# A change to a kernel

A Trainium2 kernel in Tile for eight cores. Each change is traced through the code before it is run; then its result is given, and at the end why.

## The inputs

From the reference program:

~~~python
kernel_name = 'mk_prb_d1_jaxref_r8_7be27f'
_drawn_inputs = setup_float32
def setup_float32(seed: int=0):
    np.random.seed(seed)
    _w = jnp.asarray
    def _L0_attn_setup():
        import jax, jax.numpy as jnp
        import numpy as np
        N, L, D_IN, H, HD, D_OUT = (4, 256, 128, 16, 64, 128)
        DIM = H * HD
        key = jax.random.key(0)
        ks = jax.random.split(key, 5)
        s_in = 1.0 / np.sqrt(D_IN)
        s_d = 1.0 / np.sqrt(DIM)
        return {'data': jax.random.normal(ks[0], (N, L, D_IN), jnp.float32), 'W_qkv': jax.random.uniform(ks[1], (D_IN, 3 * DIM), jnp.float32, -s_in, s_in), 'b_qkv': jax.random.uniform(ks[2], (3 * DIM,), jnp.float32, -s_in, s_in), 'W_out': jax.random.uniform(ks[3], (DIM, D_OUT), jnp.float32, -s_d, s_d), 'b_out': jax.random.uniform(ks[4], (D_OUT,), jnp.float32, -s_d, s_d)}
    _L0_attn_in = _L0_attn_setup()
    def _L0_ffn_setup():
        import jax, jax.numpy as jnp
        import numpy as np
        from jax import lax
        T, B, I, M, O = (32, 64, 128, 128, 128)
        def _xavier(key, shape):
            fan_out, fan_in = shape
            limit = float(np.sqrt(6.0 / (fan_in + fan_out)))
            return jax.random.uniform(key, shape, jnp.float32, -limit, limit)
        key = jax.random.key(0)
        ks = jax.random.split(key, 9)
        x = jax.random.normal(ks[0], (T, B, I), jnp.float32)
        return {'x': x, 'wf': _xavier(ks[1], (M, I)), 'uf': _xavier(ks[2], (M, M)), 'bf': jnp.zeros((M,), jnp.float32), 'wi': _xavier(ks[3], (M, I)), 'ui': _xavier(ks[4], (M, M)), 'bi': jnp.zeros((M,), jnp.float32), 'wc': _xavier(ks[5], (M, I)), 'uc': _xavier(ks[6], (M, M)), 'bc': jnp.zeros((M,), jnp.float32), 'wo': _xavier(ks[7], (O, I)), 'uo': _xavier(ks[8], (O, M)), 'bo': jnp.zeros((O,), jnp.float32), 'in_c': jnp.zeros((M,), jnp.float32)}
    _L0_ffn_in = _L0_ffn_setup()
    _d = {'L0_attn_data': _L0_attn_in['data'], 'L0_attn_W_qkv': _L0_attn_in['W_qkv'], 'L0_attn_b_qkv': _L0_attn_in['b_qkv'], 'L0_attn_W_out': _L0_attn_in['W_out'], 'L0_attn_b_out': _L0_attn_in['b_out'], 'L0_ffn_wf': _L0_ffn_in['wf'], 'L0_ffn_uf': _L0_ffn_in['uf'], 'L0_ffn_bf': _L0_ffn_in['bf'], 'L0_ffn_wi': _L0_ffn_in['wi'], 'L0_ffn_ui': _L0_ffn_in['ui'], 'L0_ffn_bi': _L0_ffn_in['bi'], 'L0_ffn_wc': _L0_ffn_in['wc'], 'L0_ffn_uc': _L0_ffn_in['uc'], 'L0_ffn_bc': _L0_ffn_in['bc'], 'L0_ffn_wo': _L0_ffn_in['wo'], 'L0_ffn_uo': _L0_ffn_in['uo'], 'L0_ffn_bo': _L0_ffn_in['bo'], 'L0_ffn_in_c': _L0_ffn_in['in_c']}
    _x0 = _d['L0_attn_data']
    _d['L0_attn_data'] = jax.random.normal(jax.random.fold_in(jax.random.key(0), 1), (8, 512, 128), dtype=_x0.dtype)
    del _x0
    return _d
def setup_float32(seed=0):
    import zlib
    import numpy as np
    out = dict(_drawn_inputs(seed))
    spreads = {'L0_ffn_bf': (0.0, 0.736),
     'L0_ffn_bi': (0.0, 0.698),
     'L0_ffn_bc': (0.0, 0.1),
     'L0_ffn_bo': (0.0, 0.1),
     'L0_ffn_in_c': (0.0, 0.8)}
    factors = {'L0_attn_W_qkv': 3.775, 'L0_attn_b_out': 3.666}
    for name, (base, spread) in spreads.items():
        noise = np.random.default_rng([zlib.crc32(name.encode()), seed]).standard_normal(out[name].shape)
        drawn = base * np.exp(spread * noise) if base else spread * noise
        out[name] = jnp.asarray(drawn.astype(out[name].dtype))
    for name, factor in factors.items():
        out[name] = (out[name] * factor).astype(out[name].dtype)
    return out
def setup_inputs():
    return {k: jnp.asarray(v).astype(jnp.bfloat16) for k, v in setup_float32(0).items()}
~~~

## The kernel

This version passes the check below.

~~~python
from contextlib import ExitStack
import concourse.bass as bass
from concourse import mybir
from concourse.masks import make_identity
from concourse.replica_groups import get_cc_xor_peer_info
AF = mybir.ActivationFunctionType
ALU = mybir.AluOpType
BF = mybir.dt.bfloat16
F32 = mybir.dt.float32
ET = mybir.EngineType
PSUM = bass.MemoryType.PSUM
ALL8 = [list(range(8))]
RL_MIN, RL_MAX = 2.0**-60, 2.0**60
N_RL = 15 * 4 + 2 * 128
NP = 8
def input_shard_spec():
    return {"L0_attn_data": (("core_a", "core_b", "hbm"), None, None)}
def kernel(tc, ins, outs):
    nc = tc.nc
    full = lambda h: h[tuple(slice(None) for _ in h.shape)]
    ins = {k: full(v) for k, v in ins.items()}
    out = full(outs[0])
    with ExitStack() as es:
        cp = es.enter_context(tc.tile_pool(name="const", bufs=1))
        wp = es.enter_context(tc.tile_pool(name="work", bufs=2))
        ppool = es.enter_context(tc.tile_pool(name="pp", bufs=4))
        ps_s = es.enter_context(tc.tile_pool(name="ps_s", bufs=2, space=PSUM))
        ps_y = es.enter_context(tc.tile_pool(name="ps_y", bufs=1, space=PSUM))
        ps_m = es.enter_context(tc.tile_pool(name="ps_m", bufs=3, space=PSUM))
        xl = cp.tile([128, 8, 64], BF, name="xl")
        call = cp.tile([128, 8, 64], BF, name="call")
        y_all = [cp.tile([128 if j == 0 else 64, 8, 2, 128], BF, name=f"yall{j}") for j in range(3)]
        ok_all = cp.tile([128, 8, 1], F32, name="ok_all")
        y_redo = cp.tile([128, 8, 512], BF, name="y_redo")
        cc = es.enter_context(
            tc.collective(
                replica_groups=ALL8,
                shared_outs=[xl[:], call[:]] + [y[:] for y in y_all] + [ok_all[:], y_redo[:]],
                sems=7,
            )
        )
        es.enter_context(
            tc.manual_schedule(engines={ET.PE, ET.Activation, ET.DVE, ET.Pool, ET.SP})
        )
        x_sb = cp.tile([128, 4, 128], BF, name="x_sb")
        x_hi = cp.tile([128, 2, 128], BF, name="x_hi")
        w_sb = cp.tile([128, 3072], BF, name="w_sb")
        wout = cp.tile([128, NP, 128], BF, name="wout")
        brow = cp.tile([128, 128], BF, name="brow")
        ffw = cp.tile([128, 8, 128], BF, name="ffw")
        bo_b = cp.tile([128, 128], BF, name="bo_b")
        bout_b = cp.tile([128, 128], BF, name="bout_b")
        ident = cp.tile([128, 128], BF, name="ident")
        zz = cp.tile([128, 512], BF, name="zz")
        V = cp.tile([128, 4, 16, 65], BF, name="V")
        eps = cp.tile([128, 1], F32, name="eps")
        W = ins["L0_attn_W_qkv"]
        w3 = w_sb[:].rearrange("p (k c) -> p k c", k=3)
        W3 = W.rearrange("p (k c) -> p k c", k=3)
        gate_names = ["wf", "wc", "wi", "wo", "uf", "uc", "ui", "uo"]
        nc.sync.dma_start(x_sb[:], ins["L0_attn_data"].flatten().rearrange("(p t d) -> p t d", p=128, t=4))
        nc.sync.dma_start(w3[:, :, 0:256], W3[:, :, 0:256])
        nc.scalar.preload_act_table(AF.Sqrt)
        nc.vector.memset(zz[:], 0.0)
        nc.vector.memset(brow[:], 0.0)
        nc.vector.memset(eps[:], 1e-5)
        make_identity(nc, ident[:])
        nc.sync.dma_start(brow[0:24, :], ins["L0_attn_b_qkv"].rearrange("(r c) -> r c", r=24))
        for j, n in enumerate(["in_c", "bf", "bc", "bi"]):
            nc.sync.dma_start(brow[24 + j : 25 + j, :], ins["L0_ffn_" + n].rearrange("(r c) -> r c", r=1))
        for j in (0, 1, 2, 4, 5):
            nc.gpsimd.dma_start(ffw[:, j, :], ins["L0_ffn_" + gate_names[j]])
        nc.gpsimd.memset(V[:, :, :, 64:65], 1.0)
        for j in (3, 6, 7):
            nc.sync.dma_start(ffw[:, j, :], ins["L0_ffn_" + gate_names[j]])
        for k in (2, 1, 0):
            nc.sync.dma_start(w3[:, k, 256:1024], W3[:, k, 256:1024])
        xf = ins["L0_attn_data"].flatten().rearrange("(b p f d) -> f p b d", b=2, p=64, f=4)
        for a in range(2):
            nc.sync.dma_start(x_hi[a * 64 : a * 64 + 64], xf[2 + a])
        for dst, n in ((bo_b, "L0_ffn_bo"), (bout_b, "L0_attn_b_out")):
            nc.sync.dma_start(dst[:], ins[n].rearrange("(r c) -> r c", r=1).to_broadcast([128, 128]))
        wq = lambda hp: w_sb[:, hp * 128 : hp * 128 + 128]
        wk = lambda hp: w_sb[:, 1024 + hp * 128 : 1024 + hp * 128 + 128]
        wv = lambda hp: w_sb[:, 2048 + hp * 128 : 2048 + hp * 128 + 128]
        mm = nc.tensor.matmul
        yac = ps_y.tile([128, 4, 128], F32, name="yac")
        def warm(n, cols=512):
            for j in range(n):
                mm(yac[:].rearrange("p a b -> p (a b)")[:, 0:cols], zz[:, 0:128], zz[:, 0:cols],
                   start=True, stop=True, skip_group_check=True)
        stats = cp.tile([128, 4, 6], F32, name="stats")
        mv = cp.tile([128, 4, 2], F32, name="mv")
        rstd = cp.tile([128, 4], F32, name="rstd")
        sd = cp.tile([128, 4], F32, name="sd")
        xn = cp.tile([128, 4, 128], BF, name="xn")
        xnT = cp.tile([128, 512], BF, name="xnT")
        def ln_stats(h):
            for t in (2 * h, 2 * h + 1):
                nc.vector.bn_stats(stats[:, t, :], x_sb[:, t, :])
            for t in (2 * h, 2 * h + 1):
                nc.vector.bn_aggr(mv[:, t, :], stats[:, t, :])
            sl = slice(2 * h, 2 * h + 2)
            nc.scalar.activation(sd[:, sl], mv[:, sl, 1], AF.Sqrt, bias=eps[:])
        def ln_apply(h):
            sl = slice(2 * h, 2 * h + 2)
            nc.vector.reciprocal(rstd[:, sl], sd[:, sl])
            for t in (2 * h, 2 * h + 1):
                nc.vector.tensor_scalar(
                    xn[:, t, :], x_sb[:, t, :], mv[:, t, 0:1], rstd[:, t : t + 1],
                    op0=ALU.subtract, op1=ALU.mult,
                )
        def ln_transpose(h):
            pt = ps_m.tile([128, 2, 128], BF, name="pt", tag="m")
            for j in range(2):
                nc.tensor.transpose(pt[:, j, :], xn[:, 2 * h + j, :], ident[:])
            return pt
        bcol = cp.tile([128, 28], F32, name="bcol")
        KT_all = cp.tile([128, NP, 512], BF, name="kt")
        QT_all = cp.tile([128, NP, 512], BF, name="qt")
        KT = [KT_all[:, hp, :] for hp in range(NP)]
        QT = [QT_all[:, hp, :] for hp in range(NP)]
        def proj_k(hp):
            ps = ps_m.tile([128, 512], F32, name="pk", tag="m")
            mm(ps[:], wk(hp), xnT[:], start=True, stop=True)
            nc.vector.tensor_scalar(KT[hp], ps[:], bcol[:, 8 + hp : 9 + hp], None, op0=ALU.add)
        def proj_q(hp):
            ps = ps_m.tile([128, 512], F32, name="pq", tag="m")
            mm(ps[:], wq(hp), xnT[:], start=True, stop=True)
            nc.vector.tensor_scalar(QT[hp], ps[:], bcol[:, hp : hp + 1], None, op0=ALU.add)
        def proj_q_half(h):
            def run(hp):
                cols = slice(h * 256, h * 256 + 256)
                ps = ps_m.tile([128, 256], F32, name="pqh", tag="m")
                mm(ps[:], wq(hp), xnT[:, cols], start=True, stop=True)
                nc.vector.tensor_scalar(QT[hp][:, cols], ps[:], bcol[:, hp : hp + 1], None, op0=ALU.add)
            return run
        def proj_v(hp):
            ps = ps_m.tile([128, 4, 128], F32, name="pvv", tag="m")
            for t in range(4):
                mm(ps[:, t, :], xnT[:, t * 128 : (t + 1) * 128], wv(hp), start=t == 0, stop=t == 3, skip_group_check=True)
            nc.vector.tensor_copy(
                V[:, :, 2 * hp : 2 * hp + 2, 0:64], ps[:].rearrange("p t (h d) -> p t h d", h=2)
            )
        ffT = cp.tile([128, 8, 128], BF, name="ffT")
        def lstm_weights(half):
            p = ps_m.tile([128, 4, 128], BF, name="pw", tag="m")
            for j in range(4):
                nc.tensor.transpose(p[:, j, :], ffw[:, half * 4 + j, :], ident[:])
            nc.vector.tensor_scalar(
                ffT[:, half * 4 : half * 4 + 4 : 2, :], p[:, 0:4:2, :], 0.5, None, op0=ALU.mult
            )
            nc.vector.tensor_copy(ffT[:, half * 4 + 1 : half * 4 + 4 : 2, :], p[:, 1:4:2, :])
        st = [cp.tile([128, 4, 64], F32, name=f"st{i}") for i in range(2)]
        cbf = [cp.tile([128, 64], BF, name=f"cbf{i}") for i in range(2)]
        def lstm_fold():
            nc.gpsimd.tensor_tensor(
                ffw[:, 0:3, 1:128], ffw[:, 0:3, 1:128], ffw[:, 0:3, 0:1].to_broadcast([128, 3, 127]), op=ALU.subtract
            )
            nc.gpsimd.tensor_copy(ffw[:, 0:3, 0], bcol[:, 25:28])
        def lstm_init():
            nc.gpsimd.memset(xl[0:1], 1.0)
            nc.gpsimd.tensor_copy(st[0][:, 0, :], bcol[:, 24:25].to_broadcast([128, 64]))
            nc.gpsimd.tensor_copy(cbf[0][:], bcol[:, 24:25].to_broadcast([128, 64]))
            nc.gpsimd.tensor_copy(bv7[:], bcol[:, 23:24].to_broadcast([128, 128]))
        def lstm_gates(n):
            g = ps_m.tile([128, 3, 64], F32, name="g", tag="m")
            for j in range(3):
                mm(g[:, j, :], ffT[:, j, :], xl[:, n, :], start=j == 0, stop=False, skip_group_check=True)
            return g
        def lstm_gates_c(n, g):
            for j in range(3):
                mm(g[:, j, :], ffT[:, 4 + j, :], cbf[n % 2][:], start=False, stop=j == 2, skip_group_check=True)
        def lstm_rest(n, g):
            s, s2 = st[n % 2], st[(n + 1) % 2]
            nc.scalar.activation(s[:, 1:4, :], g[:], AF.Tanh)
            nc.gpsimd.tensor_scalar(s[:, 1::2, :], s[:, 1::2, :], 0.5, 0.5, op0=ALU.mult, op1=ALU.add)
            m = wp.tile([128, 2, 64], F32, name="m")
            nc.gpsimd.tensor_tensor(m[:], s[:, 0::2, :], s[:, 1::2, :], op=ALU.mult)
            nc.gpsimd.tensor_tensor(cbf[(n + 1) % 2][:], m[:, 0, :], m[:, 1, :], op=ALU.add)
            if n < 7:
                nc.gpsimd.tensor_tensor(s2[:, 0, :], m[:, 0, :], m[:, 1, :], op=ALU.add)
        hz = cp.tile([128, 4, 128], F32, name="hz")
        xh = cp.tile([128, 4, 128], F32, name="xh")
        def c_exchange():
            inc = cc.remote_dma_broadcast_einops(
                call[:], cbf[0][:], remote_sem=cc.sems[1], repeat="R p f -> S p R f"
            )
            cc.wait_inc(cc.sems[1], inc, acquire=[call[:]])
        def x_bias():
            for h, x in enumerate((x_sb[:, 0:2], x_hi[:])):
                nc.gpsimd.tensor_tensor(
                    xh[:, 2 * h : 2 * h + 2], x, bout_b[:].unsqueeze(1).to_broadcast([128, 2, 128]), op=ALU.add
                )
        def h_out():
            ps = ps_m.tile([128, 4, 128], F32, name="hps", tag="m")
            cf = call[:].rearrange("p r f -> p (r f)")
            for t in range(4):
                cols = slice(t * 128, t * 128 + 128)
                mm(ps[:, t, :], xnT[:, cols], ffT[:, 3, :], start=t == 0, stop=False, skip_group_check=True)
                mm(ps[:, t, :], cf[:, cols], ffT[:, 7, :], start=False, stop=t == 3, skip_group_check=True)
            nc.vector.tensor_tensor(hz[:], ps[:], bo_b[:].unsqueeze(1).to_broadcast([128, 4, 128]), op=ALU.add)
        def h_tanh():
            nc.scalar.activation(hz[:], hz[:], AF.Tanh)
            nc.gpsimd.tensor_tensor(xh[:], xh[:], hz[:], op=ALU.add)
        OT = cp.tile([128, NP, 512], BF, name="OT")
        P = {}
        def s_tiles(u):
            nt = u[2]
            nk = 4 // nt
            return nk, 128 * nt, 4 // nk
        def qk(u, j):
            hp, t0, _ = u
            nk, nq, _ = s_tiles(u)
            s = ps_s.tile([128, 2, nk, nq], F32, name="s", tag="s")
            for k in range(nk):
                kt = j * nk + k
                for hd in range(2):
                    pr = slice(hd * 64, hd * 64 + 64)
                    mm(
                        s[:, hd, k, :], KT[hp][pr, kt * 128 : (kt + 1) * 128],
                        QT[hp][pr, t0 * 128 : t0 * 128 + nq],
                        start=k == 0, stop=k == nk - 1, skip_group_check=True,
                    )
            return s
        def exp(u, j, s):
            nk, nq, _ = s_tiles(u)
            p = ppool.tile([128, 2, nk, nq], BF, name="p")
            nc.scalar.activation(p[:], s[:], AF.Exp, scale=0.125)
            P[u, j] = p
        PV = {}
        def pv(u, kts=range(4), pool=ps_m, tag="m"):
            hp, t0, nt = u
            if 0 in kts:
                PV[u] = pool.tile([128, 2, 2, 65], F32, name="pvps", tag=tag)
            pv_ps = PV[u]
            nk, _, _ = s_tiles(u)
            for kt in kts:
                for qt in range(nt):
                    for hd in range(2):
                        mm(
                            pv_ps[:, qt, hd, :], P[u, kt // nk][:, hd, kt % nk, qt * 128 : (qt + 1) * 128],
                            V[:, kt, hp * 2 + hd, :], start=(kt == 0 and qt == 0 and hd == 0),
                            stop=(kt == 3 and qt == nt - 1 and hd == 1), skip_group_check=True,
                        )
        O = {}
        rl_all = cp.tile([128, N_RL, 1], F32, name="rl_all")
        rl_used = [0]
        def norm(u):
            nt = u[2]
            pv_ps = PV[u]
            k = rl_used[0]
            rl_used[0] += 2 * nt
            rl = rl_all[:, k : k + 2 * nt, :].rearrange("p (a b) c -> p a b c", b=2)
            sums = pv_ps[:, 0:nt, :, 64:65]
            o = wp.tile([128, 2, 2, 64], BF, name="o")
            O[u] = o
            nc.vector.reciprocal(rl, sums)
            nc.vector.tensor_tensor(
                o[:, 0:nt], pv_ps[:, 0:nt, :, 0:64], rl.to_broadcast([128, nt, 2, 64]), op=ALU.mult
            )
        def flip_sums(u, ps):
            for hd in range(2):
                for kt in range(4):
                    mm(
                        ps[hd * 64 : hd * 64 + 64, 0:128], one_v[:], P[u, 0][:, hd, kt, :],
                        start=kt == 0, stop=kt == 3, skip_group_check=True,
                    )
        def flip_pv(u, ps):
            for hd in range(2):
                for kt in range(4):
                    mm(
                        ps[hd * 64 : hd * 64 + 64, 0:128], V[:, kt, u[0] * 2 + hd, 0:64], P[u, 0][:, hd, kt, :],
                        start=kt == 0, stop=kt == 3, skip_group_check=True,
                    )
        def flip_recip(ps):
            k = rl_used[0]
            rl_used[0] += 128
            rl = rl_all[:, k : k + 128, 0]
            nc.vector.reciprocal(rl, ps[:, 0:128])
            return rl
        def flip_norm(u, ps, rl):
            t = u[1]
            nc.vector.tensor_tensor(OT[:, u[0], t * 128 : t * 128 + 128], ps[:, 0:128], rl, op=ALU.mult)
        def y_bias(u):
            mm(yac[:, u[1], :], bv7[:], wout[:, u[0], :], start=False, stop=False, skip_group_check=True)
        def o_transpose(u, act=False):
            o_evac(u, o_turn(u), act)
        def o_turn(u):
            hp, t0, nt = u
            pt = ps_m.tile([128, 2, 128], BF, name="pto", tag="m")
            for qt in range(nt):
                nc.tensor.transpose(pt[:, qt, :], O[u][:, qt].rearrange("p h d -> p (h d)"), ident[:])
            return pt
        def o_evac(u, pt, act=False):
            hp, t0, nt = u
            dst, src = OT[:, hp, t0 * 128 : (t0 + nt) * 128], pt[:, 0:nt].rearrange("p a b -> p (a b)")
            if act:
                nc.scalar.activation(dst, src, AF.Identity, bias=bcol[:, 16 + hp : 17 + hp])
            else:
                nc.vector.tensor_scalar(dst, src, bcol[:, 16 + hp : 17 + hp], None, op0=ALU.add)
        def y_part(u):
            hp, t0, nt = u
            for t in range(t0, t0 + nt):
                mm(
                    yac[:, t, :], OT[:, hp, t * 128 : (t + 1) * 128], wout[:, hp, :],
                    start=hp == 0 and t == 0, stop=hp == NP - 1, skip_group_check=True,
                )
        y_sb = [cp.tile([128, 2 if j == 0 else 1, 128], BF, name=f"y{j}") for j in range(3)]
        def y_copy(j):
            t0, nt = ((0, 2), (2, 1), (3, 1))[j]
            nc.vector.tensor_tensor(y_sb[j][:], yac[:, t0 : t0 + nt, :], xh[:, t0 : t0 + nt], op=ALU.add)
        def send(js):
            for arm in tc.SwitchCoreId([ET.Pool], n=256):
                r = arm.logical % 8
                peer = get_cc_xor_peer_info(arm.logical, r, node_id_4=arm.node_id_4)
                for j in js:
                    dst = y_all[j][:, r]
                    if j == 0:
                        moves = [(dst.rearrange("p a b -> p (a b)"), y_sb[j][:].rearrange("p a b -> p (a b)"))]
                    else:
                        moves = [(dst[:, a, :], y_sb[j][a * 64 : a * 64 + 64, 0, :]) for a in range(2)]
                    for d, src in moves:
                        cc.remote_dma(
                            d, src, remote_sem=cc.sems[2 + j], pid=peer.peer_pid,
                            routing_id=peer.peer_routing_id, dma_engine_mask=peer.peer_dma_mask,
                        )
                    if r == 0:
                        masks = [
                            get_cc_xor_peer_info(arm.logical + q, q, node_id_4=arm.node_id_4).peer_dma_mask
                            for q in range(8)
                        ]
                        cc.wait_inc(
                            cc.sems[2 + j], len(moves) * sum(bin(m).count("1") for m in masks),
                            acquire=[y_all[j][:]],
                        )
        pid = nc.sync.partition_id()
        def store():
            with tc.If(pid == 0):
                nc.sync.dma_start(out.rearrange("r (p f) o -> p r f o", f=4)[:, :, 0:2, :], y_all[0][:])
                for b in range(2):
                    rows = out[:, b * 256 : b * 256 + 256, :].rearrange("r (p f) o -> p r f o", f=4)
                    nc.sync.dma_start(rows[:, :, 2:4, :], y_all[1 + b][:])
        ones = cp.tile([128, 128], F32, name="ones")
        nc.gpsimd.memset(ones[:], 1.0)
        one_v = cp.tile([128, 64], BF, name="one_v")
        nc.gpsimd.memset(one_v[:], 1.0)
        bv7 = cp.tile([128, 128], BF, name="bv7")
        def all_in_range():
            ok = cp.tile([128, N_RL], F32, name="ok")
            cnt = cp.tile([128, 1], F32, name="cnt")
            total = cp.tile([128, 1], mybir.dt.int32, name="total")
            rl2 = rl_all[:].rearrange("p a b -> p (a b)")
            nc.vector.tensor_scalar(ok[:], rl2, RL_MIN, None, op0=ALU.is_ge)
            nc.vector.scalar_tensor_tensor(
                ok[:], rl2, RL_MAX, ok[:], op0=ALU.is_le, op1=ALU.mult, accum_out=cnt[:]
            )
            inc = cc.remote_dma_broadcast_einops(
                ok_all[:], cnt[:], remote_sem=cc.sems[5], repeat="R p f -> S p R f"
            )
            cc.wait_inc(cc.sems[5], inc, acquire=[ok_all[:]])
            ps = ps_m.tile([128, 8], F32, name="okps", tag="m")
            mm(ps[:], ones[:], ok_all[:].rearrange("p a b -> p (a b)"), start=True, stop=True)
            with nc.allow_low_precision("counts below 2**24 are exact"):
                nc.vector.tensor_reduce(total[:], ps[:], axis=mybir.AxisListType.X, op=ALU.add)
            return nc.values_load(
                total[0:1, 0:1], engines=(ET.PE, ET.Activation, ET.DVE, ET.Pool, ET.SP), min_val=0, max_val=N_RL * 1024
            )
        def redo():
            yb = ps_s.tile([128, 4, 128], F32, name="yb", tag="s")
            mm(yb[:].rearrange("p a b -> p (a b)"), zz[:, 0:128], zz[:], start=True, stop=False, skip_group_check=True)
            with tc.For_i(0, NP) as hp, tc.For_i(0, 4) as t:
                one = lambda ap: ap.rearrange("p a b -> p (a b)")
                o = wp.tile([128, 128], BF, name="o_r")
                q = wp.tile([128, 128], BF, name="q_r")
                k = wp.tile([128, 512], BF, name="k_r")
                nc.scalar.copy(q[:], one(QT_all[:, bass.ds(hp, 1), bass.ds(t * 128, 128)]))
                nc.scalar.copy(k[:], one(KT_all[:, bass.ds(hp, 1), :]))
                for hd in range(2):
                    pr = slice(hd * 64, hd * 64 + 64)
                    sc = ps_m.tile([128, 512], F32, name="sc", tag="m")
                    mm(sc[:], q[pr, :], k[pr, :], start=True, stop=True)
                    mx = wp.tile([128, 1], F32, name="mx")
                    nc.vector.reduce_max(mx[:], sc[:], axis=mybir.AxisListType.X)
                    nc.vector.tensor_scalar(mx[:], mx[:], -0.125, None, op0=ALU.mult)
                    p = wp.tile([128, 4, 128], BF, name="p_r")
                    nc.scalar.activation(one(p[:]), sc[:], AF.Exp, bias=mx[:], scale=0.125)
                    pt = ps_m.tile([128, 4, 128], BF, name="pt_r", tag="m")
                    for kt in range(4):
                        nc.tensor.transpose(pt[:, kt, :], p[:, kt, :], ident[:])
                    pts = wp.tile([128, 4, 128], BF, name="pts")
                    nc.vector.tensor_copy(pts[:], pt[:])
                    ov = ps_m.tile([128, 65], F32, name="ov", tag="m")
                    for kt in range(4):
                        mm(ov[:], pts[:, kt, :], one(V[:, kt, bass.ds(hp * 2 + hd, 1), :]), start=kt == 0, stop=kt == 3)
                    rs = wp.tile([128, 1], F32, name="rs")
                    nc.vector.reciprocal(rs[:], ov[:, 64:65])
                    nc.vector.tensor_scalar(o[:, pr], ov[:, 0:64], rs[:], None, op0=ALU.mult)
                pt = ps_m.tile([128, 128], BF, name="pto_r", tag="m")
                nc.tensor.transpose(pt[:], o[:], ident[:])
                ot = wp.tile([128, 128], BF, name="ot_r")
                nc.vector.tensor_scalar(ot[:], pt[:], bcol[:, bass.ds(hp + 16, 1)], None, op0=ALU.add)
                mm(
                    one(yb[:, bass.ds(t, 1), :]), ot[:], one(wout[:, bass.ds(hp, 1), :]),
                    start=False, stop=False, skip_group_check=True,
                )
            y_r = cp.tile([128, 512], BF, name="y_r")
            y_r4 = y_r[:].rearrange("p (t o) -> p t o", t=4)
            nc.vector.tensor_tensor(y_r4, yb[:], xh[:], op=ALU.add)
            inc = cc.remote_dma_broadcast_einops(
                y_redo[:], y_r[:], remote_sem=cc.sems[6], repeat="R p f -> S p R f"
            )
            cc.wait_inc(cc.sems[6], inc, acquire=[y_redo[:]])
            yr = y_redo[:].rearrange("p r (t o) -> p r t o", t=4)
            with tc.If(pid == 0):
                rows = out.rearrange("r (p f) o -> p r f o", f=4)
                nc.sync.dma_start(rows[:, :, 0:2, :], yr[:, :, 0:2, :])
                for b in range(2):
                    for a in range(2):
                        nc.sync.dma_start(
                            rows[b * 64 : b * 64 + 64, :, 2 + a, :], yr[a * 64 : a * 64 + 64, :, 2 + b, :]
                        )
        U = [(hp, t0, 2) for hp in range(4) for t0 in (0, 2)]
        U += [(hp, 0, 2) for hp in range(4, 8)] + [(hp, 2, 2) for hp in range(4, 7)]
        TAIL = [(7, 2, 1), (7, 3, 1)]
        K, Q, Vp = proj_k, proj_q, proj_v
        Qlo, Qhi = proj_q_half(0), proj_q_half(1)
        PIECES = {
            0: [(Vp, 0)],
            1: [None, (K, 2)],
            2: [(Qlo, 2), (Vp, 1)],
            3: [(Qhi, 2), (Vp, 2)],
            4: [(Qlo, 3), (K, 3)],
            5: [(Qhi, 3), (Vp, 3)],
            6: [(Qlo, 4), (K, 4)],
            7: [(Qlo, 5), (K, 5)],
            8: [(Vp, 4), (K, 6)],
            9: [(Qlo, 6), (Vp, 5), (Qlo, 7)],
            10: [(K, 7), (Vp, 6)],
            11: [(Qhi, 4), (Vp, 7)],
            12: [(Qhi, 5), (Qhi, 6)],
            13: [(Qhi, 7)],
        }
        FIRST_STEP, H_SLOT = 1, 11
        def half_proj(ps, w, h):
            mm(ps[:, 0:256], w, xnT[:, h * 256 : h * 256 + 256], start=True, stop=True, skip_group_check=True)
            return ps
        warm(8)
        ln_stats(0)
        ln_stats(1)
        nc.scalar.preload_act_table(AF.Exp)
        ptb = ps_s.tile([128, 128], BF, name="ptb", tag="s")
        ln_apply(0)
        ln_apply(1)
        flat = lambda ap: ap.rearrange("p a b -> p (a b)")
        pt0 = ln_transpose(0)
        nc.tensor.transpose(ptb[:], brow[:], ident[:])
        nc.scalar.copy(bcol[:], ptb[:, 0:28])
        nc.vector.tensor_copy(xnT[:, 0:256], flat(pt0[:]))
        pt1 = ln_transpose(1)
        nc.scalar.copy(
            xnT[:, 256:512].rearrange("k (b a p) -> k a b p", b=2, a=2),
            pt1[:].rearrange("k a (b p) -> k a b p", b=2),
        )
        bank = lambda: ps_m.tile([128, 512], F32, name="half", tag="m")
        add_bias = lambda dst, ps, c: nc.vector.tensor_scalar(dst, ps[:, 0:256], bcol[:, c : c + 1], None, op0=ALU.add)
        act_bias = lambda dst, ps, c: nc.scalar.activation(dst, ps[:, 0:256], AF.Identity, bias=bcol[:, c : c + 1])
        qlo = half_proj(bank(), wq(0), 0)
        klo = half_proj(flat(yac[:]), wk(0), 0)
        act_bias(QT[0][:, 0:256], qlo, 0)
        add_bias(KT[0][:, 0:256], klo, 8)
        inc = cc.remote_dma_broadcast_einops(
            xl[:], xnT[:].rearrange("p (s f) -> p s f", s=8), remote_sem=cc.sems[0],
            rearrange="R P S F -> S P R F",
        )
        cc.wait_inc(cc.sems[0], inc, acquire=[xl[:]])
        lstm_fold()
        nc.gpsimd.dma_start(wout[:], ins["L0_attn_W_out"].rearrange("(c p) o -> p c o", p=128))
        lstm_init()
        khi = half_proj(bank(), wk(0), 1)
        add_bias(KT[0][:, 256:512], khi, 8)
        qhi = half_proj(bank(), wq(0), 1)
        act_bias(QT[0][:, 256:512], qhi, 0)
        step = 0
        n_u = len(U)
        for i in range(n_u):
            early = i >= 2 and U[i - 2] == (NP - 1, 0, 2)
            for j in range(2):
                if j == 1 and i == 0:
                    proj_k(1)
                if j == 1 and i == 1:
                    lstm_weights(1)
                s = qk(U[i], j)
                if i == H_SLOT + 1 and j == 0:
                    h_tanh()
                exp(U[i], j, s)
            pieces = PIECES.get(i, ())
            if i >= 2:
                o_transpose(U[i - 2])
            if pieces and pieces[0]:
                f, p = pieces[0]
                f(p)
            if i == 0:
                proj_q(1)
                lstm_weights(0)
            if i == H_SLOT:
                h_out()
            if i >= 1:
                pv(U[i - 1])
                if early:
                    y_part(U[i - 2])
                norm(U[i - 1])
                if early:
                    y_copy(0)
                    send([0])
            stepping = i >= FIRST_STEP and step < 8
            if stepping:
                g = lstm_gates(step)
            if i >= 2 and not early:
                y_part(U[i - 2])
            if stepping:
                lstm_gates_c(step, g)
                lstm_rest(step, g)
                step += 1
                if step == 8:
                    c_exchange()
            if i == H_SLOT - 1:
                x_bias()
            for f, p in pieces[1:]:
                f(p)
        ua, ub = TAIL
        uy, uz = U[n_u - 2 :]
        exp(ua, 0, qk(ua, 0))
        pv(uz, (0, 1))
        pt_y = o_turn(uy)
        exp(ub, 0, qk(ub, 0))
        pv(uz, (2, 3))
        o_evac(uy, pt_y)
        norm(uz)
        sums_a = bank()
        flip_sums(ua, sums_a)
        rl_a = flip_recip(sums_a)
        pv_a = bank()
        flip_pv(ua, pv_a)
        flip_norm(ua, pv_a, rl_a)
        y_bias(ua)
        y_bias(ub)
        y_part(uy)
        pt_z = o_turn(uz)
        o_evac(uz, pt_z, act=True)
        sums_b = ps_s.tile([128, 512], F32, name="sums_b", tag="s")
        flip_sums(ub, sums_b)
        rl_b = flip_recip(sums_b)
        pv_b = ps_s.tile([128, 512], F32, name="pv_b", tag="s")
        flip_pv(ub, pv_b)
        y_part(uz)
        y_part(ua)
        y_copy(1)
        flip_norm(ub, pv_b, rl_b)
        y_part(ub)
        y_copy(2)
        send([1, 2])
        store()
        with tc.If(all_in_range() < N_RL * 1024):
            redo()
~~~

## The check

Each version is built for the chip and then run in the instruction-level simulator with its race detector on. The run must end, and the outputs must be finite and agree with the reference within bounds. A version can fail by a data race, a semaphore race, a deadlock, NaN or inf, wrong values, a read of memory that it has not written, or a refusal by the build. The simulator fills memory that was never written with NaN and refuses most reads of bytes that still belong to an earlier tile. Tile gives a tile its slot at its first write; tiles of one tag take their slots in the order in which the code first writes them, while other ready work may be reordered; a deadlock over slots is found when the kernel is built.

## Change 1, to the kernel above

~~~diff
--- before.py
+++ after.py
@@ -11,7 +11,6 @@
 PSUM = bass.MemoryType.PSUM
 ALL8 = [list(range(8))]
 RL_MIN, RL_MAX = 2.0**-60, 2.0**60
-N_RL = 15 * 4 + 2 * 128
 NP = 8
 def input_shard_spec():
     return {"L0_attn_data": (("core_a", "core_b", "hbm"), None, None)}
@@ -244,7 +243,7 @@
                             stop=(kt == 3 and qt == nt - 1 and hd == 1), skip_group_check=True,
                         )
         O = {}
-        rl_all = cp.tile([128, N_RL, 1], F32, name="rl_all")
+        rl_all = cp.tile([128, 64, 1], F32, name="rl_all")
         rl_used = [0]
         def norm(u):
             nt = u[2]
@@ -259,13 +258,6 @@
             nc.vector.tensor_tensor(
                 o[:, 0:nt], pv_ps[:, 0:nt, :, 0:64], rl.to_broadcast([128, nt, 2, 64]), op=ALU.mult
             )
-        def flip_sums(u, ps):
-            for hd in range(2):
-                for kt in range(4):
-                    mm(
-                        ps[hd * 64 : hd * 64 + 64, 0:128], one_v[:], P[u, 0][:, hd, kt, :],
-                        start=kt == 0, stop=kt == 3, skip_group_check=True,
-                    )
         def flip_pv(u, ps):
             for hd in range(2):
                 for kt in range(4):
@@ -273,15 +265,31 @@
                         ps[hd * 64 : hd * 64 + 64, 0:128], V[:, kt, u[0] * 2 + hd, 0:64], P[u, 0][:, hd, kt, :],
                         start=kt == 0, stop=kt == 3, skip_group_check=True,
                     )
+        def flip_sums(u, ps):
+            for hd in range(2):
+                for kt in range(4):
+                    mm(
+                        ps[:, hd : hd + 1], P[u, 0][:, hd, kt, :], V[:, kt, u[0] * 2 + hd, 64:65],
+                        start=hd == 0 and kt == 0, stop=hd == 1 and kt == 3, skip_group_check=True,
+                    )
         def flip_recip(ps):
             k = rl_used[0]
-            rl_used[0] += 128
-            rl = rl_all[:, k : k + 128, 0]
-            nc.vector.reciprocal(rl, ps[:, 0:128])
+            rl_used[0] += 2
+            rl = rl_all[:, k : k + 2, 0]
+            nc.vector.reciprocal(rl, ps[:, 0:2])
             return rl
-        def flip_norm(u, ps, rl):
+        def flip_out(u, ps):
             t = u[1]
-            nc.vector.tensor_tensor(OT[:, u[0], t * 128 : t * 128 + 128], ps[:, 0:128], rl, op=ALU.mult)
+            for hd in range(2):
+                pr = slice(hd * 64, hd * 64 + 64)
+                mm(
+                    ps[:, hd * 128 : hd * 128 + 128], OT[pr, u[0], t * 128 : t * 128 + 128], wout[pr, u[0], :],
+                    start=hd == 0, stop=hd == 1, skip_group_check=True,
+                )
+        def flip_add(dst, ps, rl, hd, base):
+            nc.vector.scalar_tensor_tensor(
+                dst, ps[:, hd * 128 : hd * 128 + 128], rl[:, hd : hd + 1], base, op0=ALU.mult, op1=ALU.add
+            )
         def y_bias(u):
             mm(yac[:, u[1], :], bv7[:], wout[:, u[0], :], start=False, stop=False, skip_group_check=True)
         def o_transpose(u, act=False):
@@ -343,11 +351,9 @@
                     nc.sync.dma_start(rows[:, :, 2:4, :], y_all[1 + b][:])
         ones = cp.tile([128, 128], F32, name="ones")
         nc.gpsimd.memset(ones[:], 1.0)
-        one_v = cp.tile([128, 64], BF, name="one_v")
-        nc.gpsimd.memset(one_v[:], 1.0)
         bv7 = cp.tile([128, 128], BF, name="bv7")
         def all_in_range():
-            ok = cp.tile([128, N_RL], F32, name="ok")
+            ok = cp.tile([128, 64], F32, name="ok")
             cnt = cp.tile([128, 1], F32, name="cnt")
             total = cp.tile([128, 1], mybir.dt.int32, name="total")
             rl2 = rl_all[:].rearrange("p a b -> p (a b)")
@@ -361,10 +367,10 @@
             cc.wait_inc(cc.sems[5], inc, acquire=[ok_all[:]])
             ps = ps_m.tile([128, 8], F32, name="okps", tag="m")
             mm(ps[:], ones[:], ok_all[:].rearrange("p a b -> p (a b)"), start=True, stop=True)
-            with nc.allow_low_precision("counts below 2**24 are exact"):
+            with nc.allow_low_precision("counts up to 65536 are exact"):
                 nc.vector.tensor_reduce(total[:], ps[:], axis=mybir.AxisListType.X, op=ALU.add)
             return nc.values_load(
-                total[0:1, 0:1], engines=(ET.PE, ET.Activation, ET.DVE, ET.Pool, ET.SP), min_val=0, max_val=N_RL * 1024
+                total[0:1, 0:1], engines=(ET.PE, ET.Activation, ET.DVE, ET.Pool, ET.SP), min_val=0, max_val=65536
             )
         def redo():
             yb = ps_s.tile([128, 4, 128], F32, name="yb", tag="s")
@@ -537,29 +543,35 @@
         pv(uz, (2, 3))
         o_evac(uy, pt_y)
         norm(uz)
-        sums_a = bank()
-        flip_sums(ua, sums_a)
-        rl_a = flip_recip(sums_a)
-        pv_a = bank()
-        flip_pv(ua, pv_a)
-        flip_norm(ua, pv_a, rl_a)
+        two_banks = lambda: ps_s.tile([128, 2, 512], F32, name="fl", tag="s")
+        za, zb = [cp.tile([128, 2, 128], F32, name=f"z{j}") for j in range(2)]
+        fa = two_banks()
+        flip_pv(ua, fa[:, 0])
+        nc.vector.tensor_copy(OT[:, NP - 1, 256:384], fa[:, 0, 0:128])
+        flip_sums(ua, fa[:, 1])
+        rl_a = flip_recip(fa[:, 1])
         y_bias(ua)
         y_bias(ub)
         y_part(uy)
         pt_z = o_turn(uz)
         o_evac(uz, pt_z, act=True)
-        sums_b = ps_s.tile([128, 512], F32, name="sums_b", tag="s")
+        ya = bank()
+        flip_out(ua, ya)
+        flip_add(za[:, 0], ya, rl_a, 0, xh[:, 2])
+        fb = two_banks()
+        flip_pv(ub, fb[:, 0])
+        nc.scalar.copy(OT[:, NP - 1, 384:512], fb[:, 0, 0:128])
+        sums_b = bank()
         flip_sums(ub, sums_b)
+        y_part(uz)
+        flip_add(za[:, 1], ya, rl_a, 1, za[:, 0])
         rl_b = flip_recip(sums_b)
-        pv_b = ps_s.tile([128, 512], F32, name="pv_b", tag="s")
-        flip_pv(ub, pv_b)
-        y_part(uz)
-        y_part(ua)
-        y_copy(1)
-        flip_norm(ub, pv_b, rl_b)
-        y_part(ub)
-        y_copy(2)
+        nc.vector.tensor_tensor(y_sb[1][:, 0], yac[:, 2], za[:, 1], op=ALU.add)
+        nc.vector.tensor_tensor(zb[:, 0], yac[:, 3], xh[:, 3], op=ALU.add)
+        flip_out(ub, fb[:, 1])
+        flip_add(zb[:, 1], fb[:, 1], rl_b, 0, zb[:, 0])
+        flip_add(y_sb[2][:, 0], fb[:, 1], rl_b, 1, zb[:, 1])
         send([1, 2])
         store()
-        with tc.If(all_in_range() < N_RL * 1024):
+        with tc.If(all_in_range() < 65536):
             redo()
~~~

### Trace

1. The diff, hunk by hunk.
 - `N_RL` goes, and `rl_all` becomes `[128, 64, 1]`.
 - `flip_sums` swaps operands: P is stationary, the ones column of V moves, and the output is `ps[:, hd : hd + 1]`.
 - `flip_recip` takes 2 columns instead of 128.
 - `flip_norm` is replaced by `flip_out` (two matmuls on `pr` halves of OT and wout) and by `flip_add` (DVE, one head each).
 - `one_v` goes. `ok` is `[128, 64]`, and the limit is 65536.
 - The tail takes `two_banks` tiles `fa` and `fb` from tag "s", `ya` and `sums_b` from tag "m", and SBUF tiles `z0` and `z1`. `y_part(ua)`, `y_part(ub)`, `y_copy(1)` and `y_copy(2)` go.

2. Does `rl_all` fill exactly? U holds 8 + 4 + 3 = 15 units of nt = 2, and `rl_used[0] += 2 * nt` gives 60. `flip_recip(ua)` takes columns 60–61 and `flip_recip(ub)` takes 62–63. All 64 columns are written before `all_in_range` reads them. The count is 64 × 128 partitions × 8 cores = 65536, which equals the comparison and `max_val`. The sum is exact in fp32.

3. `flip_sums` operands: lhsT `P[u, 0][:, hd, kt, :]` is [128 keys, 128 queries] and rhs `V[:, kt, u[0] * 2 + hd, 64:65]` is [128, 1], so the output is [128, 1]. The ones come from `nc.gpsimd.memset(V[:, :, :, 64:65], 1.0)`. At hd=0, kt=0 `start` clears the bank's bits and column 0 is overwritten; kt=1..3 add. At hd=1, kt=0 there is no start, column 1's bit is clear, so it overwrites; kt=3 adds last. All eight matmuls use the full 128 rows, so one row tile serves them. The sums are right, with queries on partitions, as `rl[:, hd : hd + 1]` needs.

4. Slots of tag "s". An `s` tile is [128, 2, 4, 128] fp32, 4096 bytes, two banks; `fl` is 2 × 512 × 4 = 4096 bytes, the same. PSUM holds 2 × 2 + 1 + 3 = 8 banks. The order of first writes is s(ua), s(ub), fa, fb, then `yb` in redo. fa needs `exp(ua)` done and fb needs `exp(ub)` done; both stand earlier in the code. `yb` needs fa's readers, also earlier. No cycle appears here.

5. Slots of tag "m", 3 of them: PV[uz], pt_y, pt_z, ya, sums_b, okps. ya can take PV[uz]'s slot after `norm(uz)`, which precedes it. sums_b can take pt_y's after `o_evac(uy, pt_y)`. okps can take pt_z's after its ACT evacuation. Every release lies before the requester in program order, so this closes too.

6. `flip_pv(ua, fa[:, 0])` writes partitions `hd * 64 : hd * 64 + 64`, columns 0–127: different column tiles, one bank, disjoint partitions. The Trainium skill's PSUM page says different column tiles may access one bank at the same time. The start of hd=1 covers quadrants 64–127 only, so hd=0's values stand. The copy to `OT[:, NP - 1, 256:384]` reads fa bank 0 while `flip_sums` fills fa bank 1: separate banks.

7. `flip_out(ua, ya)` run by hand. hd=0: `pr` = 0:64, lhsT `OT[0:64, 7, 256:384]`, rhs `wout[0:64, 7, :]`, output `ya[:, 0:128]`. hd=1: `pr` = 64:128, lhsT `OT[64:128, 7, 256:384]`, rhs `wout[64:128, 7, :]`, output `ya[:, 128:256]`. K is 64 in both. Row position follows the operands' start partition, so these are row tiles 0 and 64. ya is `[128, 512]` fp32: 2048 bytes, exactly one bank. Both outputs cover all 128 partitions of that bank.

8. Can the two matmuls be in the array together? They are consecutive on PE with nothing between them. The Trainium skill's TensorE page says tiles in different row groups run concurrently, starting a few ns apart. Its PSUM page says different row tiles may not access the same bank at the same time, that software must keep them apart, and that two such writes into one bank × quadrant raise a collision at 4 or more fp32 columns; here there are 128. In-order completion does not separate 128-column streams that overlap. Queue order is thus not enough, and Tile gives two TensorE instructions only queue order.

9. Does another line separate them? The passing `qk` also uses row tiles 0 and 64, but writes `s[:, hd, k, :]`, where hd steps 512 fp32, so each head has its own bank. `redo` takes a fresh `sc` tile per hd. In `flip_out` the step is `hd * 128` columns, 512 bytes, inside one bank. No semaphore or DVE read stands between hd=0 and hd=1. The suspicion stays open as a fault. `flip_out(ub, fb[:, 1])` repeats it at fb's second bank.

10. The accumulate bits of step 7: start on hd=0 clears the bank, and hd=1 without start overwrites columns 128–255. Taken serially, the values would be correct.

11. `flip_add` operands: one PSUM input, an SBUF fp32 pointer scalar, and an SBUF base. `za[:, 0]` is written before it is the base of the hd=1 call, and `zb[:, 0]` likewise. `xh[:, 2]` and `xh[:, 3]` come from `h_tanh`, far earlier. The two DVE adds on `yac` follow `y_part(uz)` in code, and `y_bias(ua)`, `y_bias(ub)` supply the V bias of pair 7. yac lacks a stop for t=2,3, but every matmul that writes it has `skip_group_check=True`, and the skill says that hardware allows a synchronised read mid-group.

12. `send([1, 2])` reads `y_sb[1]` and `y_sb[2]`, each wholly written ([128, 1, 128], index 0). Increment counts are untouched. SBUF shrinks: rl_all and ok each lose 252 columns of fp32, more than the 2048 bytes that z0 and z1 add.

13. Weighing: counts, slots, shapes and values close. What remains is `flip_out`: two row tiles writing one PSUM bank with nothing ordering them, on every run and twice in the tail. The first to be met is expected at `ya`, as a bank conflict, so a data race is forecast.

Verdict before the run: it fails with a data race (chance of passing: 9 in 100).

### Result

The version failed with a data race.

~~~text
concourse.bass_interp.WorkerRaceCondition: Worker process crashed during simulation: 1 (exit code 1), 2 (exit code 1), 3 (exit code 1), 4 (exit code 1), 5 (exit code 1), 6 (exit code 1), 7 (exit code 1), 8 (exit code 1)
Worker 1 raised bass_rust.PsumBankConflict: PSUM bank conflict (core 0): PE WRITE(half_1424) and the earlier PE WRITE(half_1424) both use PSUM bank 6, partitions 0-31, and nothing orders them: the earlier instruction is PE instruction #1172 and engine PE is only synchronized with PE instructions through #1142. PSUM collision: two Tensor Engine matmuls from different row tiles (stationary operands at SBUF partitions 0 and 64, tiling mode 64x128) write the same PSUM bank quadrant (partitions 0-127 and 0-127) without ordering. The PE array runs different row tiles of one tiling mode concurrently; [cut]
Prior Instruction I-1425 :  PE Matmult out=[dt.float32@half_1424_set:[[512, 128], [1, 128]]] in=[dt.bfloat16@wout_127_set+896:[[1024, 64], [1, 128]], dt.bfloat16@OT_184_set+3840:[[4096, 64], [1, 128]]] start_tensor_calc=True stop_tensor_calc=False tile_size=(64, 128) tile_position=(0, 0) ldweights=False  layer=timed_kernel
Current Instruction I-1426 :  PE Matmult out=[dt.float32@half_1424_set+128:[[512, 128], [1, 128]]] in=[dt.bfloat16@wout_127_set+66432:[[1024, 64], [1, 128]], dt.bfloat16@OT_184_set+265984:[[4096, 64], [1, 128]]] start_tensor_calc=False stop_tensor_calc=True tile_size=(64, 128) tile_position=(64, 0) ldweights=False  update:S[PE_88]+=2 layer=timed_kernel
Prior Instruction Traceback:
File "kernel.py", line 559, in kernel
flip_out(ua, ya)
File "kernel.py", line 285, in flip_out
mm(
~~~

## Trying a fix

Steps 7 to 9 found this: I-1425 and I-1426 are the two `flip_out(ua, ya)` matmuls, at row tiles 0 and 64, both in bank 6 as `half_1424`. Each head needs its own bank; `fb[:, 1]` repeats the slip. The two banks of `fa` and `fb` supply them without another slot.

~~~diff
--- before.py
+++ after.py
@@ -284,10 +284,10 @@
                 pr = slice(hd * 64, hd * 64 + 64)
                 mm(
-                    ps[:, hd * 128 : hd * 128 + 128], OT[pr, u[0], t * 128 : t * 128 + 128], wout[pr, u[0], :],
-                    start=hd == 0, stop=hd == 1, skip_group_check=True,
+                    ps[:, hd, 0:128], OT[pr, u[0], t * 128 : t * 128 + 128], wout[pr, u[0], :],
+                    start=True, stop=True, skip_group_check=True,
                 )
         def flip_add(dst, ps, rl, hd, base):
             nc.vector.scalar_tensor_tensor(
-                dst, ps[:, hd * 128 : hd * 128 + 128], rl[:, hd : hd + 1], base, op0=ALU.mult, op1=ALU.add
+                dst, ps[:, hd, 0:128], rl[:, hd : hd + 1], base, op0=ALU.mult, op1=ALU.add
             )
         def y_bias(u):
@@ -556,7 +556,6 @@
         pt_z = o_turn(uz)
         o_evac(uz, pt_z, act=True)
-        ya = bank()
-        flip_out(ua, ya)
-        flip_add(za[:, 0], ya, rl_a, 0, xh[:, 2])
+        flip_out(ua, fa)
+        flip_add(za[:, 0], fa, rl_a, 0, xh[:, 2])
         fb = two_banks()
         flip_pv(ub, fb[:, 0])
@@ -565,11 +564,11 @@
         flip_sums(ub, sums_b)
         y_part(uz)
-        flip_add(za[:, 1], ya, rl_a, 1, za[:, 0])
+        flip_add(za[:, 1], fa, rl_a, 1, za[:, 0])
         rl_b = flip_recip(sums_b)
         nc.vector.tensor_tensor(y_sb[1][:, 0], yac[:, 2], za[:, 1], op=ALU.add)
         nc.vector.tensor_tensor(zb[:, 0], yac[:, 3], xh[:, 3], op=ALU.add)
-        flip_out(ub, fb[:, 1])
-        flip_add(zb[:, 1], fb[:, 1], rl_b, 0, zb[:, 0])
-        flip_add(y_sb[2][:, 0], fb[:, 1], rl_b, 1, zb[:, 1])
+        flip_out(ub, fb)
+        flip_add(zb[:, 1], fb, rl_b, 0, zb[:, 0])
+        flip_add(y_sb[2][:, 0], fb, rl_b, 1, zb[:, 1])
         send([1, 2])
         store()
~~~

Each head now writes its own bank, and `start=True` on both begins each sum afresh. The reuse is ordered: the copies into OT have read bank 0, and `flip_recip` has read bank 1 of `fa`, before PE overwrites them. `fa` lives longer, but only `yb` in `redo` wants its slot, after its readers. Tag "m" loses one tile. A fault behind the first, such as rounding of the unnormalised OT, remains the smaller risk. Chance of passing: 88 in 100.

The patched version passed the check.

The run confirms that one bank per head removes the conflict, with values in bounds; it was not run on a chip. The patch cures the fault at both calls and keeps the flipped sums and the split output. It adds one wait: `flip_out(ua, fa)` at hd=1 now also waits for `flip_recip(fa[:, 1])` to read its bank, which the separate tile `ya` did not need. No hunk was tested alone.

## Why change 1 failed

The deciding rule stands in the message and in the Trainium skill's page "PSUM — Partial Sum Buffer": different row tiles may not write one bank at the same time, and software must keep them apart. Before the change, `y_part` contracted over all 128 rows in one matmul for each query tile, so no two row tiles met there.

A chip would be harmed: that page reports error 1004 at 4 or more fp32 columns per matmul, and here there are 128.

The trace in hindsight. The forecast before the run was right. Steps 7 and 8 decided it: row tiles 0 and 64, one 2048-byte bank, queue order only. Step 9 closed the search by contrast with `qk`, where each head has its own bank.

Recounted: 15 × 4 + 2 + 2 = 64 columns; 64 × 128 × 8 = 65536; 8 PSUM banks; an `s` tile of 4096 bytes; 252 × 4 × 2 = 2016 bytes saved against 2048 for z0 and z1.

Step 12 is false where it says "SBUF shrinks: rl_all and ok each lose 252 columns of fp32, more than the 2048 bytes that z0 and z1 add". The loss is 2016 bytes, less than 2048; only the 128 bytes of `one_v`, which it does not count, make the total shrink. Step 11's "`zb[:, 0]` likewise" is inexact: for `ub`, `zb[:, 0]` is the base of the hd=0 call and `zb[:, 1]` that of the hd=1 call; both are written before they are read, so its conclusion stands.

The failing run stopped before the second collision, at `flip_out(ub, fb[:, 1])`; the patched version gives its heads separate banks too.

To carry over. When a change splits a contraction over partitions, so that matmuls of one tiling mode take stationary operands from different row tiles, such as partitions 0 and 64, check that their outputs lie in different PSUM banks or quadrants, or that more than queue order keeps the writes apart; disjoint columns of one bank and quadrant are not enough.
